# A change to a kernel

A Trainium2 kernel in raw Bass. Each change is traced through the code before it is run; then its result is given, and at the end why.

## The inputs

From the reference program:

~~~python
kernel_name = 'mk_decoder_postln_d2_seqx_r8_1a74d7'
~~~

The reference program's inputs, by name, type and shape:

~~~text
x: float32 [16, 128, 128]
ctx_1024: float32 [16, 128, 128]
mask_Bx1xSxS2_if1: int32 [16, 1, 128, 128]
L0_attn_w_q: float32 [16, 64, 128]
L0_attn_w_k: float32 [16, 64, 128]
L0_attn_w_v: float32 [16, 64, 128]
L0_attn_w_o: float32 [1024, 128]
L0_ffn_weight: float32 [128, 128]
L0_ffn_bias: float32 [128]
L0_ffn_so_conv_w: float32 [32, 4]
L0_ffn_so_conv_b: float32 [32]
L0_ffn_so_gamma: float32 [32]
L0_ffn_so_beta: float32 [32]
L0_ffn_so_lin_w: float32 [128, 32]
L0_ffn_so_lin_b: float32 [128]
L0_ffn_si_conv_w: float32 [32, 4]
L0_ffn_si_conv_b: float32 [32]
L0_ffn_si_gamma: float32 [32]
L0_ffn_si_beta: float32 [32]
L0_ffn_si_lin_w: float32 [128, 32]
L0_ffn_si_lin_b: float32 [128]
L1_attn_Wq: float32 [128, 128]
L1_attn_Wk: float32 [128, 128]
L1_attn_Wv: float32 [128, 128]
L1_attn_Wo: float32 [128, 128]
L1_xattn_Wq: float32 [128, 128]
L1_xattn_bq: float32 [128]
L1_xattn_Wk: float32 [128, 128]
L1_xattn_bk: float32 [128]
L1_xattn_Wv: float32 [128, 128]
L1_xattn_bv: float32 [128]
L1_xattn_Wo: float32 [128, 128]
L1_xattn_bo: float32 [128]
L1_ffn_gate_w: float32 [8, 128]
L1_ffn_gate_b: float32 [8]
L1_ffn_up_w: float32 [8, 408, 128]
L1_ffn_up_b: float32 [8, 408]
L1_ffn_gp_w: float32 [8, 408, 128]
L1_ffn_gp_b: float32 [8, 408]
L1_ffn_down_w: float32 [8, 128, 408]
L1_ffn_down_b: float32 [8, 128]
~~~

## The kernel

This version passes the check below. Parts that the changes do not touch are left out, as marked.

~~~python
from contextlib import ExitStack
import numpy as np
import concourse.bass as bass
from concourse import mybir
F32 = mybir.dt.float32
BF16 = mybir.dt.bfloat16
I32 = mybir.dt.int32
U32 = mybir.dt.uint32
ALU = mybir.AluOpType
ACT = mybir.ActivationFunctionType
AX = mybir.AxisListType
B, S, D = 16, 128, 128
P = 128
# ... lines 14 to 16 left out
HU = 4
NU = H // HU
SEG = HU * S
E, F = 8, 408
FC, FP = 4, F // 4
G = 32
TOPK = 32
C = 8
# ... lines 25 to 28 left out
def need(eng, sem, value):
    if isinstance(value, int) and value <= 0:
        return
    eng.wait_ge(sem, value)
def decoder_program(nc, a, out, upto=99):
    with ExitStack() as ctx:
        def sb(name, shape, dt=F32):
            return ctx.enter_context(nc.sbuf_tensor(name, shape, dt))
# ... lines 37 to 48 left out
        ident = sb("ident", [P, P])
# ... lines 50 to 87 left out
        def layernorm(name, also_time_major=None, out_to=None):
            stats_ready, var_ready, rstd_ready = sem(name + "_stats"), sem(name + "_var"), sem(name + "_rstd")
            x_ready, t_ready, xt_ready = sem(name + "_x"), sem(name + "_t"), sem(name + "_xt")
            with ExitStack() as scope:
                tp = [scope.enter_context(nc.psum_tensor(f"{name}_tp{i}", [P, 4, P], F32)) for i in range(2)]
                block = scope.enter_context(nc.Block())
                @block.vector
                def _(dve):
# ... lines 96 to 101 left out
                    for b in range(B):
                        nc.vector.tensor_scalar(X[:, b, :], RES[:, b, :], moments[:, b, 0:1], rstd[:, b:b + 1],
                                                ALU.subtract, ALU.mult).then_inc(x_ready, 1)
# ... lines 105 to 108 left out
                if out_to is not None:
# ... lines 110 to 112 left out
                    def _(sp):
                        for q in range(4):
                            sp.wait_ge(x_ready, 4 * q + 4)
                            sp.dma_start(rows[:, 4 * q:4 * q + 4, :], X[:, 4 * q:4 * q + 4, :]).then_inc(stored, 16)
                        sp.wait_ge(stored, 16 * 4)
                    return
                @block.tensor
                def _(pe):
                    for q in range(B // 4):
                        need(pe, xt_ready, q - 1)
                        for j in range(4):
                            pe.wait_ge(x_ready, 4 * q + j + 1)
                            ins = nc.tensor.transpose(tp[q % 2][:, j, :], X[:, 4 * q + j, :], ident[:])
                        ins.then_inc(t_ready, 1)
                @block.scalar
                def _(act):
                    for q in range(B // 4):
                        act.wait_ge(t_ready, q + 1)
                        if also_time_major is not None:
                            nc.scalar.copy(also_time_major[:, :, 4 * q:4 * q + 4].rearrange("p t b -> p b t"), tp[q % 2][:])
                        nc.scalar.copy(XT[:, 4 * q:4 * q + 4, :], tp[q % 2][:]).then_inc(xt_ready, 1)
        def attention(name, wide, allowed, WO, ZM=None, WVT=None, QT=None, KT=None, VA=None, jmask=None, umask=None,
# ... lines 135 to 147 left out
            with ExitStack() as scope:
                def lsb(what, shape, dt=F32):
                    return scope.enter_context(nc.sbuf_tensor(f"{name}_{what}", shape, dt))
                def lps(what, shape):
                    return scope.enter_context(nc.psum_tensor(f"{name}_{what}", shape, F32))
                stat = lsb("stat", [P, 2, S] if wide else [P, 2, NU, S])
                Eb = lsb("E", [P, 2, HU, S])
                Pb = lsb("P", [P, 2, HU, S])
# ... lines 156 to 160 left out
                sp = [lps(f"sp{i}", [P, HU, S]) for i in range(2)]
                tp = [lps(f"tp{i}", [P, HU, S]) for i in range(2)]
                op = lps("op", [P, HU, VW])
                otp = lps("otp", [P, 2, S])
                yp = lps("yp", [P, D])
                if wide:
                    zp = lps("zp", [P, SEG])
# ... lines 168 to 183 left out
                block = scope.enter_context(nc.Block())
                @block.gpsimd
                def _(pool):
                    if wide:
                        nc.gpsimd.memset(VS[:, :, :, DV:VW], 1.0).then_inc(ones_ready, 1)
                    def slot(i, j, live):
                        k = 8 * i + j
                        if j % NU == 0 and live(0):
# ... lines 192 to 200 left out
                            else:
                                nc.gpsimd.tensor_tensor(
                                    stat[:, r], QT[:, b, :].unsqueeze(1).to_broadcast([P, NU, S]),
                                    umask[:].unsqueeze(2).to_broadcast([P, NU, S]), ALU.mult).then_inc(stat_ready, 1)
                            if not wide:
                                nc.gpsimd.tensor_tensor(
                                    kx[:, r], KT[:, b, :].unsqueeze(1).to_broadcast([P, HU, S]),
                                    jmask[:].unsqueeze(2).to_broadcast([P, HU, S]), ALU.mult).then_inc(keys_ready, 1)
                            if maskint is not None:
                                nc.gpsimd.tensor_scalar(mb[:, r, :], mi[:, r, :], 0.0, NEG,
                                                        ALU.is_equal, ALU.mult).then_inc(bias_ready, 1)
# ... lines 212 to 222 left out
                def _(pe):
                    if wide:
                        pe.wait_ge(ones_ready, 1)
                    def slot(i, j, live):
# ... lines 227 to 236 left out
                        if live(4) and (wide or u == 3):
                            n = k - 4
                            need(pe, on_ready, n + 1)
                            need(pe, ots_ready, n if wide else (n - 3) // 4 if isinstance(n, int) else 2 * i + j // NU - 1)
                            for m in range(NOT):
                                src = ON[:, j % 2, P * m:P * m + P] if wide else ON[:, (j // NU + 1) % 2, :]
                                ins = nc.tensor.transpose(otp[:, m, :], src, ident[:])
                            ins.then_inc(ot_ready, 1)
                        if live(1):
# ... lines 246 to 248 left out
                            if wide:
                                pe.wait_ge(zs_ready, n + 1)
                                nc.tensor.matmul(sp[(j - 1) % 2][:], stat[:, r, :], zs[:, (j - 1) % 2, :], start=True, stop=False)
                            else:
                                need(pe, keys_ready, 2 * i + (j - 1) // NU + 1)
                                nc.tensor.matmul(sp[(j - 1) % 2][:], stat[:, r, v, :], kx[:, r], start=True, stop=False)
# ... lines 255 to 257 left out
                            nc.tensor.matmul(sp[(j - 1) % 2][:], ident16[:], bias.unsqueeze(1).to_broadcast([P, HU, S]),
# ... lines 259 to 265 left out
                        if live(2):
# ... lines 267 to 269 left out
                            for h in range(HU):
                                ins = nc.tensor.transpose(tp[j % 2][:, h, :], Pb[:, j % 2, h, :], ident[:])
# ... lines 272 to 304 left out
                def _(act):
                    def slot(i, j, live):
                        k = 8 * i + j
                        if wide and live(0):
                            act.wait_ge(z_ready, k + 1)
                            need(act, s_ready, k - 1)
                            nc.scalar.copy(zs[:, j % 2, :], zp[:]).then_inc(zs_ready, 1)
                        if live(2):
# ... lines 313 to 315 left out
                            nc.scalar.copy(PT[:, j % 2], tp[j % 2][:]).then_inc(pt_ready, 1)
# ... lines 317 to 323 left out
                def _(dve):
                    def slot(i, j, live):
# ... lines 326 to 338 left out
                        if live(1):
# ... lines 340 to 342 left out
                            nc.vector.tensor_reduce(mx[:, q, :], sp[q][:], AX.X, ALU.max).then_inc(max_ready, 1)
                            dve.wait_ge(max_ready, n + 1)
                            need(dve, p_ready, n - 1)
                            nc.vector.tensor_tensor(Eb[:, q], sp[q][:], mx[:, q, :].unsqueeze(2).to_broadcast([P, HU, S]),
# ... lines 347 to 353 left out
                        if live(3):
                            n, q = k - 3, (j - 3) % 2
                            dve.wait_ge(pv_ready, n + 1)
                            nc.vector.reciprocal(rl[:, q, :], op[:, :, DV]).then_inc(rl_ready, 1)
                            dve.wait_ge(rl_ready, n + 1)
                            if wide:
                                need(dve, ot_ready, n - 1)
                                o = ON[:, q, :]
                            else:
                                v, bb = (j - 3) % NU, 2 * i + (j - 3) // NU
                                need(dve, ot_ready, bb)
                                o = ON[:, ((j - 3) // NU) % 2, 32 * v:32 * v + 32]
                            nc.vector.tensor_tensor(o.rearrange("p (h d) -> p h d", d=DV), op[:, :, 0:DV],
                                                    rl[:, q, :].unsqueeze(2).to_broadcast([P, HU, DV]),
                                                    ALU.mult).then_inc(on_ready, 1)
                        if live(4) and u == 3:
                            b = 2 * i + (j - 4) // NU
                            dve.wait_ge(y_ready, (4 * b + 4) if wide else (b + 1))
                            nc.vector.tensor_tensor(RES[:, b, :], yp[:], X[:, b, :], ALU.add).then_inc(res_ready, 1)
                            dve.wait_ge(res_ready, b + 1)
                            nc.vector.bn_stats(stats[:, b, :], RES[:, b, :]).then_inc(st_ready, 1)
                    run(dve, slot)
# ... lines 376 to 386 stand in the diff
            ut_landed = [s_(f"ut_landed{i}") for i in range(2)]
            CB = C * B
            NG = B * C * (C - 1) // 2
            first = [sum(B * (C - 1 - r) for r in range(s)) for s in range(C)]
# ... lines 391 to 397 stand in the diff
                    wp = [inner.enter_context(nc.psum_tensor(f"rec_wp{i}", [P, 4, S], F32)) for i in range(4)]
                    block = inner.enter_context(nc.Block())
                    @block.sync
                    def _(sp):
                        sp.dma_start(same[:], a["same"]).then_inc(c_loaded, 16)
                        sp.wait_ge(c_loaded, 16)
# ... lines 404 to 411 stand in the diff
                            for r in range(4):
                                ins = nc.tensor.matmul(wp[q][:, r, :], CTXT[:, 4 * q + r, :], XT[:, 4 * q + r, :],
                                                       start=True, stop=True)
                            ins.then_inc(w0x_ready, 1)
                    @block.scalar
                    def _(act):
                        for q in range(4):
                            act.wait_ge(w0x_ready, q + 1)
# ... lines 420 to 431 stand in the diff
                CF = lsb("CF", [P, 2, 1 + C, B])
                pm = lsb("pm", [P, C, B])
                t0 = lsb("t0", [P, C, B])
                sq = lsb("sq", [P, 2, B])
                gt = lsb("gt", [P, 2, C - 1, B])
# ... lines 437 to 448 stand in the diff
                    for j in range(2):
                        slot(j, j)
                    with eng.Fori(1, NBLK // 2) as i:
                        for j in range(2):
                            slot(2 * i + j, j)
# ... lines 454 to 460 stand in the diff
                        for s in range(C - 1):
                            n = C - 1 - s
                            ins = nc.gpsimd.tensor_tensor(
                                prod[:, j, first[s]:first[s] + B * n].rearrange("p (t b) -> p t b", b=B),
                                XTt[:, bass.ds(C * k + s, 1), :].to_broadcast([P, n, B]),
                                XTt[:, bass.ds(C * k + s + 1, n), :], ALU.mult)
                        ins.then_inc(prod_ready, 1)
# ... lines 468 to 482 stand in the diff
                                                ALU.mult).then_inc(u_ready, 1)
                    blocks(pool, slot)
                @block.sync
                def _(sp):
# ... lines 487 to 493 stand in the diff
                @block.tensor
# ... lines 495 to 522 stand in the diff
                                    ins = nc.tensor.matmul(fgp[:, r, :], XT[:, 4 * q + r, :], XT[:, 4 * q + r, :],
# ... lines 524 to 566 stand in the diff
                                    act.wait_ge(zeroed, 2)
                                nc.scalar.mul(GF[:, 4 * q:4 * q + 4, 0:S], fgp[:], LR).then_inc(far_gram_kept, 1)
                    blocks(act, slot)
                @block.vector
                def _(dve):
                    def slot(k, j):
                        if isinstance(k, int) and k == 0:
                            dve.wait_ge(zeroed, 1)
                            nc.vector.tensor_copy(pm[:, 0, :], W0X[:, :, 0]).then_inc(p_ready, 1)
# ... lines 576 to 583 stand in the diff
                            dve.wait_ge(t0_ready, k)
                            dve.wait_ge(near_ready, k)
                            nc.vector.tensor_tensor(pm[:, 0, :], np_[:, 0, :], t0[:, 0, :], ALU.add).then_inc(p_ready, 1)
                            nc.vector.tensor_tensor(pm[:, 1:C, :], np_[:, 1:C, :], t0[:, 1:C, :], ALU.add).then_inc(pr_ready, 1)
                        dve.wait_ge(gb_kept, k + 1)
                        for s in range(C):
                            n = C - 1 - s
                            dve.wait_ge(y_ready, C * k + s + 1)
                            y = CF[:, j, 1 + s, :]
                            nc.vector.scalar_tensor_tensor(sq[:, s % 2], y, -LR, y, ALU.mult, ALU.mult).then_inc(sq_ready, 1)
                            if n:
                                nc.vector.tensor_tensor(gt[:, s % 2, 0:n], GB[:, j, first[s]:first[s] + B * n].rearrange("p (t b) -> p t b", b=B),
                                                        y.unsqueeze(1).to_broadcast([P, n, B]), ALU.mult).then_inc(gt_ready, 1)
                            dve.wait_ge(sq_ready, C * k + s + 1)
                            decay = lambda to, src, m: nc.vector.scalar_tensor_tensor(
                                to, sq[:, s % 2].unsqueeze(1).to_broadcast([P, m, B]), 1.0, src, ALU.add, ALU.mult)
                            if n:
                                decay(qt[:, s % 2, 0:1], pm[:, s + 1:s + 2, :], 1).then_inc(q_ready, 1)
                            if n > 1:
                                decay(qt[:, s % 2, 1:n], pm[:, s + 2:C, :], n - 1).then_inc(qr_ready, 1)
# ... lines 604 to 606 left out
                            if s:
                                dve.wait_ge(yt_ready, C * k + s)
                                decay(CF[:, j, 0:s + 1, :], CF[:, j, 0:s + 1, :], s + 1).then_inc(fin_ready, 1)
                            else:
                                decay(CF[:, j, 0:1, :], CF[:, 1 - j, 0:1, :], 1).then_inc(fin_ready, 1)
# ... lines 612 to 616 left out
                    nc.vector.reciprocal(RA[:], CF[:, (NBLK - 1) % 2, 0, :]).then_inc(ra_ready, 1)
        def add_recurrence(YT):
            t_ready, res_ready, st_ready = sem("addrec_t_ready"), sem("addrec_res_ready"), sem("addrec_st_ready")
            with ExitStack() as scope:
                tp = [scope.enter_context(nc.psum_tensor(f"addrec_tp{i}", [P, 4, P], F32)) for i in range(2)]
                block = scope.enter_context(nc.Block())
                @block.tensor
                def _(pe):
                    for q in range(B // 4):
                        need(pe, res_ready, q - 1)
                        for j in range(4):
                            ins = nc.tensor.transpose(tp[q % 2][:, j, :], YT[:, 0:S, 4 * q + j], ident[:])
# ... lines 629 to 638 left out
        def narrow_operands(name, WQT, WKT, WVT, keys_from, QT, KT, VA, bias_q=None, bias_k=None, bv_row=None,
# ... lines 640 to 644 left out
            with ExitStack() as scope:
                def lps(what, shape):
                    return scope.enter_context(nc.psum_tensor(f"{name}_{what}", shape, F32))
                qp = [lps(f"qp{i}", [P, 4, S]) for i in range(2)]
                kp = [lps(f"kp{i}", [P, 4, S]) for i in range(2)]
                vp = [lps(f"vp{i}", [P, 4, D]) for i in range(2)]
                block = scope.enter_context(nc.Block())
# ... lines 652 to 675 left out
                def _(act):
                    act.wait_ge(w1_landed, W1_LANDED)
                    for q in range(B // 4):
# ... lines 679 to 682 left out
                        nc.scalar.copy(VA[:, 4 * q:4 * q + 4, :, 0:DH1],
                                       vp[q % 2][:].rearrange("p b (h d) -> p b h d", d=DH1)).then_inc(v_kept, 1)
                @block.vector
                def _(dve):
                    dve.wait_ge(w1_landed, W1_LANDED)
                    for q in range(B // 4):
                        dve.wait_ge(q_ready, q + 1)
                        if bias_q is None:
                            ins = nc.vector.tensor_scalar(QT[:, 4 * q:4 * q + 4, :], qp[q % 2][:], scale, None, ALU.mult)
                        else:
                            ins = nc.vector.tensor_scalar(QT[:, 4 * q:4 * q + 4, :], qp[q % 2][:], bias_q[:, 0:1], scale,
                                                          ALU.add, ALU.mult)
                        ins.then_inc(q_kept, 1)
        def gated_layer():
# ... lines 697 to 701 left out
            with ExitStack() as scope:
                def lsb(what, shape, dt=F32):
                    return scope.enter_context(nc.sbuf_tensor(f"gl_{what}", shape, dt))
# ... lines 705 to 716 left out
                with ExitStack() as inner:
                    xcp = [inner.enter_context(nc.psum_tensor(f"gl_xcp{i}", [G2, 4, S], F32)) for i in range(4)]
                    block = inner.enter_context(nc.Block())
                    @block.gpsimd
                    def _(pool):
                        nc.gpsimd.memset(bhalf[:], -0.5).then_inc(cleared, 1)
                        pool.wait_ge(gl_landed, GL_LANDED)
                        for v in range(2):
                            nc.gpsimd.tensor_scalar(WC[:, G * v:G * v + G], groups[:], convw[:, v:v + 1], None,
                                                    ALU.mult).then_inc(wc_ready, 1)
# ... lines 727 to 745 left out
                    def _(dve):
# ... lines 747 to 756 left out
                        nc.vector.tensor_tensor(bsc[:], brs[:], chan[:, 1:2], ALU.mult).then_inc(sc_ready, 1)
                        dve.wait_ge(sc_ready, 1)
                        nc.vector.tensor_tensor(bms[:], bag[:, 0:1], bsc[:], ALU.mult).then_inc(ms_ready, 1)
# ... lines 760 to 779 left out
                lgp = [scope.enter_context(nc.psum_tensor(f"gl_lgp{i}", [P, 2, D], F32)) for i in range(2)]
                fup = [scope.enter_context(nc.psum_tensor(f"gl_fup{i}", [P, D], F32)) for i in range(2)]
                xtp = scope.enter_context(nc.psum_tensor("gl_xtp", [P, S], F32))
                y2p = scope.enter_context(nc.psum_tensor("gl_y2p", [P, D], F32))
                block = scope.enter_context(nc.Block())
# ... lines 785 to 802 left out
                def _(pe):
                    def slot(b, r, live):
# ... lines 805 to 811 left out
                        if live(1):
# ... lines 813 to 815 left out
                            nc.tensor.transpose(xtp[:], xg[:, 1 - r, :], ident[:]).then_inc(xt_ready, 1)
# ... lines 817 to 822 left out
                def _(act):
                    def slot(b, r, live):
# ... lines 825 to 831 left out
                        if live(1):
                            act.wait_ge(xt_ready, b)
                            need(act, y_ready, b - 1)
                            nc.scalar.copy(xgt[:, 1 - r, :], xtp[:]).then_inc(xt_kept, 1)
                    run(act, slot)
                @block.vector
                def _(dve):
                    def slot(b, r, live):
# ... lines 840 to 850 left out
                        if live(0):
# ... lines 852 to 866 left out
                            nc.vector.tensor_scalar(nrs[:, r, :], rs2[:, r, :], -1.0, None, ALU.mult).then_inc(nr_ready, 1)
# ... lines 868 to 874 left out
                            nc.vector.scalar_tensor_tensor(xg[:, r, :], sel[:, r, 1, :], nrs[:, r, 1:2], X[:, b, :],
                                                           ALU.mult, ALU.mult).then_inc(xg_ready, 1)
                            dve.wait_ge(full_ready, b + 1)
                            nc.vector.scalar_tensor_tensor(t1[:, r, :], sel[:, r, 0, :], nrs[:, r, 0:1], fup[r][:],
                                                           ALU.mult, ALU.mult).then_inc(t1_ready, 1)
# ... lines 880 to 882 left out
        def experts():
            s_ = lambda what: sem(f"moe_{what}")
            (lg_ready, mx_ready, d_ready, e_ready, sum_ready, rc_ready, sc_ready, v8_ready, i8_ready, if_ready,
             den_ready, rden_ready, wt_ready, eq_ready, pr_ready, comb_ready, ct_ready, ct_kept, db_ready, acc_ready,
             cst_ready) = [
                s_(w) for w in ("lg_ready mx_ready d_ready e_ready sum_ready rc_ready sc_ready v8_ready i8_ready "
                                "if_ready den_ready rden_ready wt_ready eq_ready pr_ready comb_ready ct_ready ct_kept "
                                "db_ready acc_ready cst_ready").split()]
            with ExitStack() as scope:
                def lsb(what, shape, dt=F32):
                    return scope.enter_context(nc.sbuf_tensor(f"moe_{what}", shape, dt))
# ... lines 894 to 896 left out
                with ExitStack() as inner:
                    def isb(what, shape, dt=F32):
                        return inner.enter_context(nc.sbuf_tensor(f"moe_{what}", shape, dt))
# ... lines 900 to 913 left out
                    glp = inner.enter_context(nc.psum_tensor("moe_glp", [P, B, E], F32))
                    ctp = [inner.enter_context(nc.psum_tensor(f"moe_ctp{i}", [E, 4, S], F32)) for i in range(2)]
                    dbp = [inner.enter_context(nc.psum_tensor(f"moe_dbp{i}", [P, 4, D], F32)) for i in range(2)]
                    block = inner.enter_context(nc.Block())
# ... lines 918 to 921 left out
                    def _(pe):
# ... lines 923 to 929 left out
                        for q in range(4):
                            need(pe, ct_kept, q - 1)
                            for j in range(4):
                                ins = nc.tensor.transpose(ctp[q % 2][:, j, :], comb[:, 4 * q + j, :], ident[:])
                            ins.then_inc(ct_ready, 1)
                            pe.wait_ge(ct_kept, q + 1)
# ... lines 936 to 940 left out
                    def _(act):
# ... lines 942 to 944 left out
                        for q in range(4):
                            act.wait_ge(ct_ready, q + 1)
                            nc.scalar.copy(combT[:, 4 * q:4 * q + 4, :], ctp[q % 2][:]).then_inc(ct_kept, 1)
                    @block.vector
                    def _(dve):
                        bc = lambda ap: ap.unsqueeze(2).to_broadcast([P, B, E])
# ... lines 951 to 960 left out
                        nc.vector.tensor_tensor(score[:], ee[:], bc(rc[:]), ALU.mult).then_inc(sc_ready, 1)
# ... lines 962 to 975 left out
                        nc.vector.tensor_tensor(wt[:], v8[:, :, 0:2], rden[:].unsqueeze(2).to_broadcast([P, B, 2]),
                                                ALU.mult).then_inc(wt_ready, 1)
                        dve.wait_ge(if_ready, 1)
                        for z in range(2):
                            nc.vector.tensor_tensor(eq[:, z], number[:].unsqueeze(1).to_broadcast([P, B, E]), bc(i8f[:, :, z]),
                                                    ALU.is_equal).then_inc(eq_ready, 1)
                        dve.wait_ge(wt_ready, 1)
                        for z in range(2):
                            dve.wait_ge(eq_ready, z + 1)
                            nc.vector.tensor_tensor(pr[:, z], eq[:, z], bc(wt[:, :, z]), ALU.mult).then_inc(pr_ready, 1)
# ... lines 986 to 997 left out
                gp = [scope.enter_context(nc.psum_tensor(f"moe_gp{i}", [FP, 4, S], F32)) for i in range(2)]
                up = [scope.enter_context(nc.psum_tensor(f"moe_up{i}", [FP, 4, S], F32)) for i in range(2)]
                dn = [scope.enter_context(nc.psum_tensor(f"moe_dn{i}", [P, 4, D], F32)) for i in range(2)]
                block = scope.enter_context(nc.Block())
# ... lines 1002 to 1010 left out
                def _(pe):
                    def slot(q, j, live):
                        k = UN * q + j
                        if live(0):
                            e, f = j // FC, j % FC
                            need(pe, g_kept, k - 1)
                            rhs = XT[:, bass.ds(4 * q, 4), :]
                            nc.tensor.matmul(gp[j % 2][:], GPT[:, e, FP * f:FP * f + FP], rhs, start=True, stop=True).then_inc(g_ready, 1)
                            need(pe, h_ready, k - 1)
                            nc.tensor.matmul(up[j % 2][:], UPT[:, e, FP * f:FP * f + FP], rhs, start=True, stop=True).then_inc(u_ready, 1)
                        if live(2):
# ... lines 1022 to 1025 left out
                            for t in range(4):
                                ins = nc.tensor.matmul(dn[e % 2][:, t, :], hs[:, j % 2, t, :], DWT[:, f, e, :],
                                                       start=(f == 0 and t == 0), stop=(f == FC - 1),
                                                       skip_group_check=True)
# ... lines 1030 to 1032 left out
                def _(act):
                    def slot(q, j, live):
                        k = UN * q + j
                        if live(0):
# ... lines 1037 to 1039 left out
                            nc.scalar.activation(gs[:, j % 2], gp[j % 2][:], ACT.Identity, bias=gb[:, e, f:f + 1]).then_inc(g_kept, 1)
# ... lines 1041 to 1046 left out
                def _(dve):
                    def slot(q, j, live):
                        k = UN * q + j
                        if live(0):
# ... lines 1051 to 1054 left out
                            nc.vector.scalar_tensor_tensor(h0[:, j % 2], up[j % 2][:], ub[:, e, f:f + 1], gs[:, j % 2],
                                                           ALU.add, ALU.mult).then_inc(h_ready, 1)
                        if live(2) and j % FC == 1:
                            e, qq = ((j - 2) // FC) % E, q + (j - 2) // UN
                            dve.wait_ge(dn_ready, k - 1)
                            for t in range(4):
                                b = 4 * qq + t
                                need(dve, sum2_ready, 4 * (E * q + (j - 2) // FC) + t - 3)
                                nc.vector.scalar_tensor_tensor(RES[:, b, :], dn[e % 2][:, t, :], comb[:, b, e:e + 1],
                                                               RES[:, b, :], ALU.mult, ALU.add).then_inc(sum2_ready, 1)
# ... lines 1065 to 1070 left out
        def store_and_stop(src):
            stored = sem("stored_dbg")
            with nc.Block() as block:
                @block.sync
                def _(sp):
                    sp.dma_start(out.rearrange("b t c -> t b c"), src).then_inc(stored, 16)
                    sp.wait_ge(stored, 16)
                    sp.wait_ge(gl_landed, GL_LANDED)
                    sp.wait_ge(w1_landed, W1_LANDED)
                    sp.wait_ge(moe_landed, MOE_LANDED)
        with ExitStack() as l0:
            def lsb(name, shape, dt=F32):
                return l0.enter_context(nc.sbuf_tensor(name, shape, dt))
# ... lines 1084 to 1090 left out
            with ExitStack() as scope:
                zmp = [scope.enter_context(nc.psum_tensor(f"zmp{i}", [P, 4, D], F32)) for i in range(4)]
                block = scope.enter_context(nc.Block())
                @block.sync
                def _(sp):
                    sp.dma_start(WQ0[:], a["wq0"]).then_inc(loaded, 16)
                    sp.dma_start(WK0[:], a["wk0"]).then_inc(loaded, 16)
                    sp.dma_start(XT[:], a["xT"]).then_inc(loaded, 16)
                    sp.dma_start(X[:], a["x"].rearrange("b t c -> t b c")).then_inc(loaded, 16)
                    sp.wait_ge(loaded, 16 * 10)
                    for dst, name in gl_loads:
                        sp.dma_start(dst[:], a[name]).then_inc(gl_landed, 16)
                    sp.wait_ge(lw_cleared, 1)
                    for dst, name in gl_parts:
                        sp.dma_start(dst, a[name]).then_inc(gl_landed, 16)
                    for dst, name in w1_loads:
                        sp.dma_start(dst[:], a[name]).then_inc(w1_landed, 16)
                    for dst, name in moe_loads:
                        sp.dma_start(dst[:], a[name]).then_inc(moe_landed, 16)
# ... lines 1110 to 1114 left out
                def _(act):
                    act.dma_start(WVT0[:], a["wvT0"]).then_inc(loaded, 16)
                    act.dma_start(WO0[:], a["wo0"]).then_inc(loaded, 16)
                    act.dma_start(ident[:], a["ident"]).then_inc(loaded, 16)
                    act.dma_start(ident16[:], a["ident16"]).then_inc(loaded, 16)
                    act.dma_start(causal[:], a["causal"]).then_inc(loaded, 16)
                    act.dma_start(CTXT[:], a["ctxT"]).then_inc(loaded, 16)
                    for q in range(4):
                        act.wait_ge(zm_ready, q + 1)
                        nc.scalar.mul(ZM[:, 4 * q:4 * q + 4, :], zmp[q][:], float(DH0) ** -0.5).then_inc(zms_ready, 1)
                @block.tensor
                def _(pe):
                    pe.wait_ge(loaded, 16 * 10)
                    for q in range(4):
                        for j in range(4):
                            h = 4 * q + j
                            ins = nc.tensor.matmul(zmp[q][:, j, :], WK0[:, h, :], WQ0[:, h, :], start=True, stop=True)
                        ins.then_inc(zm_ready, 1)
            attention("a0", True, causal, WO0, ZM=ZM, WVT=WVT0)
# ... lines 1134 to 1140 stand in the diff
                return store_and_stop(X[:])
            recurrence(XTt, YT)
            add_recurrence(YT)
        if upto == 2:
            return store_and_stop(RES[:])
        layernorm("ln1")
        if upto == 3:
            return store_and_stop(X[:])
        part_ends()
        gated_layer()
        if upto == 4:
            return store_and_stop(RES[:])
        layernorm("ln2")
        if upto == 5:
            return store_and_stop(X[:])
        part_ends()
        with ExitStack() as l1:
            def lsb(name, shape, dt=F32):
                return l1.enter_context(nc.sbuf_tensor(name, shape, dt))
# ... lines 1160 to 1186 left out
def host_layout(inputs):
    n = {k: np.asarray(v) for k, v in inputs.items()}
    c = np.ascontiguousarray
    r = np.arange
    t, s = r(S)[:, None], r(S)[None, :]
    g = {
# ... lines 1193 to 1199 left out
        "ident": np.eye(P, dtype=np.float32),
        "ident16": np.eye(P, dtype=np.float32).astype(mybir.dt.np(BF16)),
        "causal": np.where(s > t, NEG, 0.0).astype(mybir.dt.np(BF16)),
    }
    sb_ = r(C * B)
    g["same"] = np.where(sb_[:, None] % B == sb_[None, :] % B, np.float32(LR), np.float32(0))
    so, si = "L0_ffn_so_", "L0_ffn_si_"
    g["convw"] = c(np.stack([n[so + "conv_w"].reshape(D), n[si + "conv_w"].reshape(D)], 1))
    g["groups"] = (r(D)[:, None] // 4 == r(G)[None, :]).astype(np.float32)
    g["chan"] = c(np.stack([np.concatenate([n[v + w] for v in (so, si)]) for w in ("conv_b", "gamma", "beta")], 1))
# ... lines 1210 to 1212 left out
    g["w1"] = c(np.stack([n["L1_attn_W" + w].T for w in "qkvo"] + [n["L1_xattn_W" + w].T for w in "qkvo"], 1))
    g["window"] = np.where((s > t) | (s < t - 16), NEG, 0.0).astype(mybir.dt.np(BF16))
    g["jmask"] = (r(P)[:, None] % 32 // DH1 == r(HU)[None, :]).astype(np.float32)
    g["umask"] = (r(P)[:, None] // 32 == r(NU)[None, :]).astype(np.float32)
    g["colb"] = c(np.stack([n["L1_xattn_bq"], n["L1_xattn_bk"]], 1))
    g["rowb"] = c(np.stack([n["L1_xattn_bv"], n["L1_xattn_bo"]], 0)[None])
# ... lines 1219 to 1221 left out
    g["number"] = np.tile(r(E).astype(np.float32)[None], (P, 1))
# ... lines 1223 to 1237 left out
~~~

## The check

Each version is built for the chip and then run in the instruction-level simulator with its race detector on. The run must end, and the outputs must be finite and agree with the reference within bounds. A version can fail by a data race, a semaphore race, a deadlock, NaN or inf, wrong values, a read of memory that it has not written, or a refusal by the build. The simulator fills memory that was never written with NaN and refuses most reads of bytes that still belong to an earlier tile. The race detector takes semaphore waits and drains, with what follows from them, as order. Queue order serves between TensorE's matmuls and transposes, except in the row-tile case below; on another engine it does not order a compute instruction's write after an earlier compute instruction's read, whatever the distance. It also counts as data races, when nothing orders them, two engines on one PSUM bank and 32-partition quadrant, reads included; two matmuls from different row tiles of one tiling mode into one bank and quadrant; and two Pool instructions in which different Q7 cores both read or both write the same 16 partitions, the cores being counted from each operand's start partition. A wait on an engine's compute instruction covers its earlier compute instructions. Most reads of SBUF or PSUM bytes last written under another tensor's name are refused, padding included.

## Change 1, to the kernel above

~~~diff
--- before.py
+++ after.py
@@ -376,11 +376,11 @@
         def recurrence(XTt, YT):
             s_ = lambda what: sem(f"rec_{what}")
             w0x_ready, w0x_kept = s_("w0x_ready"), s_("w0x_kept")
-            (far_gram_ready, far_gram_kept, zeroed, xblk_ready, gram_ready, gram_kept, masked_ready, prod_ready,
+            (far_gram_ready, far_gram_kept, zeroed, rp_ready, rpb_ready, xblk_ready, gram_ready, gram_kept, masked_ready, prod_ready,
              gb_ready, gb_kept, far_ready, ct_ready, ct_kept, near_ready, t0_ready, u_ready, ut_ready, ut_kept,
              p_ready, pr_ready, y_ready, yt_ready, sq_ready, gt_ready, q_ready, qr_ready, fin_ready, ra_ready,
              c_loaded) = [s_(w) for w in (
-                 "far_gram_ready far_gram_kept zeroed xblk_ready gram_ready gram_kept masked_ready prod_ready "
+                 "far_gram_ready far_gram_kept zeroed rp_ready rpb_ready xblk_ready gram_ready gram_kept masked_ready prod_ready "
                  "gb_ready gb_kept far_ready ct_ready ct_kept near_ready t0_ready u_ready ut_ready ut_kept "
                  "p_ready pr_ready y_ready yt_ready sq_ready gt_ready q_ready qr_ready fin_ready ra_ready "
                  "c_loaded").split()]
@@ -391,7 +391,7 @@
             with ExitStack() as scope:
                 def lsb(what, shape, dt=F32):
                     return scope.enter_context(nc.sbuf_tensor(f"rec_{what}", shape, dt))
-                W0X = lsb("W0X", [P, B, S + C])
+                W0X = lsb("W0X", [P, B, S + 2 * C])
                 same = lsb("same", [P, CB])
                 lrs = lsb("lrs", [P, P])
                 with ExitStack() as inner:
@@ -404,8 +404,8 @@
                     @block.gpsimd
                     def _(pool):
                         nc.gpsimd.memset(lrs[:], LR)
-                        nc.gpsimd.memset(XTt[:, S:S + 2 * C, :], 0.0)
-                        nc.gpsimd.memset(W0X[:, :, S:S + C], 0.0)
+                        nc.gpsimd.memset(XTt[:, S:S + 3 * C, :], 0.0)
+                        nc.gpsimd.memset(W0X[:, :, S:S + 2 * C], 0.0)
                     @block.tensor
                     def _(pe):
                         for q in range(4):
@@ -420,12 +420,12 @@
                             nc.scalar.copy(W0X[:, 4 * q:4 * q + 4, 0:S], wp[q][:]).then_inc(w0x_kept, 1)
                 def lps(what, shape):
                     return scope.enter_context(nc.psum_tensor(f"rec_{what}", shape, F32))
-                GF = lsb("GF", [P, B, S + C])
+                GF = lsb("GF", [P, B, S + 2 * C])
                 UT = lsb("UT", [P, B, D])
                 xblk = lsb("xblk", [P, 2, CB])
                 prod = lsb("prod", [P, 2, NG])
-                graw = lsb("graw", [P, CB])
-                gm = lsb("gm", [P, 2, CB])
+                graw = [lsb("graw0", [P, 3, CB]), lsb("graw1", [P, 2, CB])]
+                gm = [lsb("gm0", [P, 3, CB]), lsb("gm1", [P, 2, CB])]
                 GB = lsb("GB", [P, 2, NG])
                 cTk = lsb("cTk", [P, 2, D])
                 uTk = lsb("uTk", [P, 2, D])
@@ -437,12 +437,12 @@
                 qt = lsb("qt", [P, 2, C - 1, B])
                 RA = lsb("RA", [P, B])
                 U = lsb("U", [P, C, B])
-                rp = [lps(f"rp{i}", [P, B, C]) for i in range(2)]
-                np_ = lps("np", [P, C, B])
-                gp = lps("gp", [P, CB])
-                gbp = lps("gbp", [P, NG])
-                ctp = lps("ctp", [P, D])
-                utp = lps("utp", [P, D])
+                rp = lps("rp", [P, B, 2 * C])
+                small = lps("small", [P, 3, D])
+                np_ = small[:, 0, :].rearrange("p (t b) -> p t b", b=B)
+                ctp, utp = small[:, 1, :], small[:, 2, :]
+                gp = [lps("gp0", [P, 3, CB]), lps("gp1", [P, 2, CB])]
+                gbp = [lps(f"gbp{i}", [P, NG]) for i in range(2)]
                 fgp = lps("fgp", [P, 4, S])
                 block = scope.enter_context(nc.Block())
                 def blocks(eng, slot):
@@ -454,7 +454,7 @@
                 @block.gpsimd
                 def _(pool):
                     nc.gpsimd.memset(CF[:, 1, 0, :], 1.0).then_inc(zeroed, 1)
-                    nc.gpsimd.memset(GF[:, :, S:S + C], 0.0).then_inc(zeroed, 1)
+                    nc.gpsimd.memset(GF[:, :, S:S + 2 * C], 0.0).then_inc(zeroed, 1)
                     nc.gpsimd.memset(UT[:], 0.0).then_inc(zeroed, 1)
                     def products(k, j):
                         need(pool, gb_ready, k - 1)
@@ -468,15 +468,26 @@
                     def stationary(k, j):
                         nc.gpsimd.tensor_copy(xblk[:, j, :], XTt[:, bass.ds(C * k, C), :].rearrange("p t b -> p (t b)")
                                               ).then_inc(xblk_ready, 1)
+                    products(0, 0)
                     stationary(0, 0)
-                    products(0, 0)
+                    stationary(1, 1)
                     products(1, 1)
+                    products(2, 0)
                     def slot(k, j):
-                        pool.wait_ge(gram_kept, k + 1)
-                        need(pool, near_ready, k - 1)
-                        nc.gpsimd.tensor_tensor(gm[:, j, :], graw[:], same[:], ALU.mult).then_inc(masked_ready, 1)
-                        products(k + 2, j)
-                        stationary(k + 1, 1 - j)
+                        if j == 0:
+                            pool.wait_ge(gram_kept, k + 1)
+                            need(pool, rp_ready, k // 2 if isinstance(k, int) else k // 2)
+                            nc.gpsimd.tensor_tensor(gm[0][:], graw[0][:], same[:].unsqueeze(1).to_broadcast([P, 3, CB]),
+                                                    ALU.mult).then_inc(masked_ready, 1)
+                            pool.wait_ge(gram_kept, k + 2)
+                            need(pool, rpb_ready, k // 2 + 1)
+                            nc.gpsimd.tensor_tensor(gm[1][:], graw[1][:], same[:].unsqueeze(1).to_broadcast([P, 2, CB]),
+                                                    ALU.mult).then_inc(masked_ready, 1)
+                            stationary(k + 2, 0)
+                            stationary(k + 3, 1)
+                        else:
+                            products(k + 2, 1)
+                            products(k + 3, 0)
                         pool.wait_ge(ra_ready, k + 1)
                         need(pool, ut_ready, k)
                         nc.gpsimd.tensor_tensor(U[:], CF[:, j, 1:1 + C, :], RA[:].unsqueeze(1).to_broadcast([P, C, B]),
@@ -487,7 +498,7 @@
                     sp.wait_ge(zeroed, 3)
                     for k in range(NBLK - 1):
                         sp.wait_ge(ut_kept, k + 1)
-                        sp.wait_ge(far_ready, k + 1)
+                        sp.wait_ge(far_ready, k // 2 + 1)
                         sp.dma_start(UT[C * k:C * k + C, :, :], uTk[:, k % 2, :]).then_inc(ut_landed[k % 2], 16)
                     for j in range(2):
                         sp.wait_ge(ut_landed[j], 16 * (NBLK // 2 - j))
@@ -495,28 +506,42 @@
                 def _(pe):
                     def broadcast(k, j):
                         pe.wait_ge(prod_ready, k + 1)
-                        need(pe, gb_kept, k)
-                        nc.tensor.matmul(gbp[:], lrs[:], prod[:, j, :], start=True, stop=True).then_inc(gb_ready, 1)
+                        need(pe, gb_kept, k - 1)
+                        nc.tensor.matmul(gbp[j][:], lrs[:], prod[:, j, :], start=True, stop=True).then_inc(gb_ready, 1)
+                    def grams(k, j):
+                        pe.wait_ge(xblk_ready, k + 1)
+                        need(pe, gram_kept, k - 1)
+                        nc.tensor.matmul(gp[j][:], xblk[:, j, :], XTt[:, bass.ds(C * k + C, (3 - j) * C), :],
+                                         start=True, stop=True).then_inc(gram_ready, 1)
                     broadcast(0, 0)
+                    nc.tensor.matmul(rp[:], ident[:], W0X[:, :, 0:2 * C], start=True, stop=True,
+                                     skip_group_check=True).then_inc(rpb_ready, 1)
                     def slot(k, j):
-                        first_block = isinstance(k, int) and k == 0
-                        if not first_block:
+                        first_pair = isinstance(k, int)
+                        after_a_block = not (first_pair and k == 0)
+                        if after_a_block:
                             pe.wait_ge(fin_ready, C * k)
-                            nc.tensor.transpose(ctp[:], CF[:, 1 - j, 1:1 + C, :].rearrange("p s b -> p (s b)"),
+                            nc.tensor.transpose(ctp, CF[:, 1 - j, 1:1 + C, :].rearrange("p s b -> p (s b)"),
                                                 ident[:]).then_inc(ct_ready, 1)
+                            pe.wait_ge(masked_ready, k)
                             pe.wait_ge(ct_kept, k)
-                            pe.wait_ge(masked_ready, k)
-                            nc.tensor.matmul(np_[:], cTk[:, 1 - j, :], gm[:, 1 - j, :], start=True, stop=True).then_inc(near_ready, 1)
-                        pe.wait_ge(xblk_ready, k + 1)
-                        need(pe, gram_kept, k)
-                        nc.tensor.matmul(gp[:], xblk[:, j, :], XTt[:, bass.ds(C * k + C, C), :].rearrange("p t b -> p (t b)"),
-                                         start=True, stop=True).then_inc(gram_ready, 1)
-                        if not first_block:
+                            nc.tensor.matmul(np_, cTk[:, 1 - j, :], gm[1 - j][:, 0, :], start=True, stop=True).then_inc(near_ready, 1)
+                        if j == 0:
+                            grams(k, 0)
+                        if after_a_block:
                             pe.wait_ge(u_ready, k)
                             need(pe, ut_kept, k - 1)
-                            nc.tensor.transpose(utp[:], U[:].rearrange("p s b -> p (s b)"), ident[:]).then_inc(ut_ready, 1)
-                        broadcast(k + 1, 1 - j)
-                        if first_block:
+                            nc.tensor.transpose(utp, U[:].rearrange("p s b -> p (s b)"), ident[:]).then_inc(ut_ready, 1)
+                        if j == 0:
+                            grams(k + 1, 1)
+                            broadcast(k + 1, 1)
+                            broadcast(k + 2, 0)
+                            if after_a_block:
+                                pe.wait_ge(ut_kept, k)
+                                nc.tensor.matmul(rp[:, :, C:2 * C], uTk[:, 1, :], gm[1][:, 1, :].rearrange("p (t b) -> p b t", b=B),
+                                                 start=False, stop=True, skip_group_check=True).then_inc(rpb_ready, 1)
+                            return
+                        if first_pair:
                             for q in range(4):
                                 need(pe, far_gram_kept, q)
                                 for r in range(4):
@@ -524,43 +549,47 @@
                                                            start=True, stop=True)
                                 ins.then_inc(far_gram_ready, 1)
                             pe.wait_ge(far_gram_kept, 4)
-                        need(pe, t0_ready, k - 1)
-                        ins = nc.tensor.matmul(rp[1 - j][:], ident[:], W0X[:, :, bass.ds(C * k + C, C)], start=True,
-                                               stop=first_block, skip_group_check=True)
-                        if not first_block:
-                            pe.wait_ge(ut_landed[1 - j], 16 * ((k + 1) // 2) if isinstance(k, int) else 8 * (k - j) + 16 * j)
+                        pe.wait_ge(t0_ready, k)
+                        ins = nc.tensor.matmul(rp[:], ident[:], W0X[:, :, bass.ds(C * k + C, 2 * C)], start=True,
+                                               stop=False, skip_group_check=True)
+                        if not first_pair:
+                            for half_ in ut_landed:
+                                pe.wait_ge(half_, 8 * (k - 1))
                             for b in range(B):
-                                ins = nc.tensor.matmul(rp[1 - j][:, b, :], UT[:, b, :], GF[:, b, bass.ds(C * k + C, C)],
-                                                       start=False, stop=b == B - 1, skip_group_check=True)
+                                ins = nc.tensor.matmul(rp[:, b, :], UT[:, b, :], GF[:, b, bass.ds(C * k + C, 2 * C)],
+                                                       start=False, stop=False, skip_group_check=True)
                         ins.then_inc(far_ready, 1)
+                        pe.wait_ge(ut_kept, k)
+                        nc.tensor.matmul(rp[:], uTk[:, 0, :], gm[0][:, 1:3, :].rearrange("p h (t b) -> p b (h t)", b=B),
+                                         start=False, stop=True, skip_group_check=True).then_inc(rp_ready, 1)
                     blocks(pe, slot)
                 @block.scalar
                 def _(act):
                     def keep_gb(k, j):
                         act.wait_ge(gb_ready, k + 1)
-                        nc.scalar.copy(GB[:, j, :], gbp[:]).then_inc(gb_kept, 1)
+                        nc.scalar.copy(GB[:, j, :], gbp[j][:]).then_inc(gb_kept, 1)
                     keep_gb(0, 0)
                     def slot(k, j):
                         first_block = isinstance(k, int) and k == 0
                         if not first_block:
                             act.wait_ge(ct_ready, k)
-                            nc.scalar.copy(cTk[:, 1 - j, :], ctp[:]).then_inc(ct_kept, 1)
+                            nc.scalar.copy(cTk[:, 1 - j, :], ctp).then_inc(ct_kept, 1)
                         for s in range(C):
                             act.wait_ge(p_ready, C * k + s + 1)
                             nc.scalar.activation(CF[:, j, 1 + s, :], pm[:, s, :], ACT.Sigmoid).then_inc(y_ready, 1)
                             act.wait_ge(y_ready, C * k + s + 1)
                             nc.scalar.copy(YT[:, bass.ds(C * k + s, 1), :], CF[:, j, 1 + s:2 + s, :]).then_inc(yt_ready, 1)
-                            if s == 1:
-                                act.wait_ge(gram_ready, k + 1)
-                                need(act, masked_ready, k)
-                                nc.scalar.copy(graw[:], gp[:]).then_inc(gram_kept, 1)
-                            if s == 2 and not first_block:
+                            if s == 0 and not first_block:
                                 act.wait_ge(ut_ready, k)
                                 need(act, ut_landed[1 - j], 16 * ((k - 1) // 2) if isinstance(k, int) else 8 * (k - j) + 16 * j - 16)
-                                nc.scalar.copy(uTk[:, 1 - j, :], utp[:]).then_inc(ut_kept, 1)
+                                nc.scalar.copy(uTk[:, 1 - j, :], utp).then_inc(ut_kept, 1)
+                            if j == 0 and s in (1, 2):
+                                act.wait_ge(gram_ready, k + s)
+                                need(act, masked_ready, k + s - 2)
+                                nc.scalar.copy(graw[s - 1][:], gp[s - 1][:]).then_inc(gram_kept, 1)
                             if s == 4:
                                 keep_gb(k + 1, 1 - j)
-                        if first_block:
+                        if isinstance(k, int) and j == 1:
                             for q in range(4):
                                 act.wait_ge(far_gram_ready, q + 1)
                                 if q == 0:
@@ -576,8 +605,11 @@
                             nc.vector.tensor_copy(pm[:, 1:C, :], W0X[:, :, 1:C].rearrange("p b t -> p t b")).then_inc(pr_ready, 1)
                         else:
                             dve.wait_ge(fin_ready, C * k)
-                            dve.wait_ge(far_ready, k)
-                            nc.vector.tensor_tensor(t0[:], rp[j][:].rearrange("p b t -> p t b"),
+                            if j == 0:
+                                dve.wait_ge(rp_ready, k // 2)
+                            else:
+                                dve.wait_ge(rpb_ready, (k + 1) // 2)
+                            nc.vector.tensor_tensor(t0[:], rp[:, :, C * j:C * j + C].rearrange("p b t -> p t b"),
                                                     CF[:, 1 - j, 0:1, :].to_broadcast([P, C, B]), ALU.mult).then_inc(t0_ready, 1)
                             need(dve, u_ready, k - 1)
                             nc.vector.reciprocal(RA[:], CF[:, 1 - j, 0, :]).then_inc(ra_ready, 1)
@@ -1134,7 +1166,7 @@
         if upto == 0:
             return store_and_stop(RES[:])
         with ExitStack() as l0:
-            XTt = l0.enter_context(nc.sbuf_tensor("XTt", [P, S + 2 * C, B], F32))
+            XTt = l0.enter_context(nc.sbuf_tensor("XTt", [P, S + 3 * C, B], F32))
             YT = l0.enter_context(nc.sbuf_tensor("YT", [P, S, B], F32))
             layernorm("ln0", also_time_major=XTt[:, 0:S, :])
             if upto == 1:
~~~

### Trace

1. Hunks in diff order.
   - Semaphores: `rp_ready` and `rpb_ready` are added to both lists at the same position.
   - `W0X`, `GF`: width S+2C = 144. `XTt`: S+3C = 152 rows, with the matching memsets widened.
   - `graw`, `gm`: become pairs [P,3,128] and [P,2,128].
   - PSUM: one `rp` [P,16,16] (1024 B). `small` [P,3,128] (1536 B) holds `np_`, `ctp` and `utp`. `gp0` is 1536 B, `gp1` 1024 B, two `gbp` are 1792 B each, `fgp` is 2048 B.
   - Pool: prologue reordered; even slots mask two grams and copy two stationaries, odd slots make two products.
   - Sync: `far_ready` is awaited at k//2+1.
   - PE: grams and broadcasts in pairs; far, near-far and `rpb` matmuls accumulate into `rp`.
   - ACT: `uTk` kept at s=0, grams kept at s=1 and s=2 of even slots, far gram after slot 1.
   - DVE: t0 waits for `rp_ready` or `rpb_ready`.

2. Bounds, with NBLK = 16 (S/C). `grams(14,0)` reads rows 120..144, `grams(15,1)` 128..144. `stationary(17,1)` reads 136..144. At slot 15, `products(18,0)` starts at 144 and needs at most 152, equal to S+3C. The far reads at k=15 use columns 128..144 of `W0X` and `GF`. All fit, and each padded region is written by `memset(XTt[:, S:S + 3 * C, :], 0.0)` and its two companions.

3. Legality of operands. `gp[0]` takes 3·128 = 384 columns from 24·16 = 384, and `rp` takes 256. All are below 512 and each destination is smaller than a bank. The rhs of the grams is now three-dimensional while the output is [3,128] or [2,128]; the earlier `np_[:]` [C,B] against a flat `gm` shows the builder accepting equal counts of different shape. SBUF growth is 512·3 + 2048 + 1536 = 5120 B; the total cannot be formed from the printed lines.

4. Could the new order stall? First trips:
   - PE prologue: `broadcast(0,0)` waits for `prod_ready` 1, which Pool issues first. The `rp` seed raises `rpb_ready` to 1.
   - PE slot 0: `grams(0,0)` and `grams(1,1)` need `xblk_ready` 1 and 2, both from the prologue. `broadcast(1)` needs `prod_ready` 2; `broadcast(2)` needs 3 and `gb_kept` 1, from `keep_gb(0, 0)`.
   - Pool `products(2,0)` needs `gb_ready` 1, already due.
   - Pool slot 0: `gram_kept` 1 and 2 come from ACT slot 0 at s=1 and s=2; `rpb_ready` 1 is met.
   - DVE slot 1 waits for `rpb_ready` (1+1)//2 = 1. PE slot 1 needs `masked_ready` 1, then `u_ready` 1.
   - The far-gram loop is drained by ACT after its slot 1, whose wait for `gb_ready` 3 at s=4 is met by a broadcast already issued. Then `rp_ready` reaches 1 for DVE slot 2.
   - PE slot 2: `rpb` waits for `ut_kept` 2, from ACT slot 2 at s=0, which needs `ut_ready` 2, issued earlier in the same PE slot. DVE slot 3 then meets `rpb_ready` 2.
   - Middle trip k=8: grams need `gram_kept` 7 and 8, both from slot 6's pair. Last pair: `products(17)` and `products(18)` need `gb_ready` 16 and 17; PE slot 14 issues broadcasts 15 and 16, making 17.
   No cycle appears.

5. Does `rp` conflict between DVE and PE? In slot 2 DVE reads `rp[:, :, 0:C]` after `rp_ready` 1, while PE later writes the upper half. That PE write waits for `ut_kept` 2. ACT's copy at s=0 sits behind `p_ready` 17, which DVE raises after `dve.wait_ge(t0_ready, k)`. So the t0 read is finished first. The new start matmul in slot 3 is held by `pe.wait_ge(t0_ready, k)`. This bank is ordered.

6. Accumulation in `rp`: the identity matmul with `start=True` covers all 256 columns, and the later ones use `start=False`. The seed for pair 0 is used by slot 1 without accumulation, which matches a history of only block 0 being multiplied by `gm[1 - j]` in `np_`. Nothing is cleared by a second group in this bank.

7. The `small` bank. `np_`, `ctp` and `utp` were separate PSUM tensors and are now columns of one 1536 B tensor, over the same 128 partitions. The Trainium skill's PSUM page states that two engines on one bank and quadrant collide even at disjoint columns, reads included. So every pair among PE writes, ACT reads and DVE reads of it needs an order.
   - `ctp` write, then ACT `copy(cTk[:, 1 - j, :], ctp)`, then PE `pe.wait_ge(ct_kept, k)` before `np_`. Ordered.
   - `np_` write, then DVE waits for `near_ready` k. Ordered.
   - `utp` write against DVE's `np_` reads: is there a wait?

8. Slot k=1, traced.
   - DVE: `t0` is computed; `reciprocal(RA[:], ...)` raises `ra_ready` to 1; then `dve.wait_ge(t0_ready, k)`, `dve.wait_ge(near_ready, k)`, and two adds read `np_[:, 0, :]` and `np_[:, 1:C, :]`.
   - Pool slot 0: `pool.wait_ge(ra_ready, k + 1)` is met by that reciprocal; `U` is written and `u_ready` becomes 1.
   - PE: the `np_` matmul raises `near_ready` to 1; j=1 skips `grams`; `pe.wait_ge(u_ready, k)` passes on 1; `need(pe, ut_kept, k - 1)` is 0; `transpose(utp, ...)` writes `small`.
   Nothing PE awaits follows the adds: `u_ready` comes from the reciprocal, which DVE issues before them. No `p_ready` or `pr_ready` wait stands on PE before the transpose. PE may therefore write `utp` while DVE reads `np_`, in all four quadrants.

9. A second pair: ACT at s=0 reads `utp` after `p_ready` 9, `y_ready` 9 and `ut_ready` 1. `p_ready` 9 is raised by the first add only; the second, reading `np_[:, 1:C, :]`, raises `pr_ready`, which ACT has not awaited there. ACT and DVE reads of `small` are unordered too. The same happens at every k from 1 to 15.

10. Would allocation separate the three views? Each [P,128] slice is 512 B, contiguous in one tensor. Beginning on a bank, 1536 B stays in that bank. The old PSUM list fits eight banks at one bank per tensor, the new one fits seven, consistent with whole-bank placement.

11. Remaining places. `gp` and `gbp` are double-buffered, with `gram_kept` and `gb_kept` waits at k-1 before reuse. `gm[0]` is rewritten at Pool slot 2 only after `rp_ready` 1, and `gm[1]` after `rpb_ready` 2. `uTk` reuse is behind `ut_landed`, and the DMA's `far_ready` wait precedes its write of `UT`. These close.

12. Weighing: no deadlock or bound fault was found, and values would be right in a serial order. The unordered `small` accesses in slot 1 hold on any schedule for a detector that takes waits and drains, with what follows from them, as order. The forecast is a data race on the PSUM bank of `small`, first between DVE's reads of `np_` and PE's transpose into `utp` or ACT's read of it.

Verdict before the run: it fails with a data race (chance of passing: 5 in 100).

### Result

The version failed with a data race.

~~~text
PsumBankConflict: PSUM bank conflict (core 0): DVE READ(rec_small) and the earlier PE WRITE(rec_small) both use PSUM bank 1, partitions 0-31, and nothing orders them: the earlier instruction is PE instruction #1241 and engine DVE is only synchronized with PE instructions through #1240.
Prior Instruction I-1754 :  PE Matmult wait:S[rec_u_ready]>=1 out=[dt.float32@rec_small_set+256:[[384, 128], [1, 128]]] in=[dt.float32@ident_set:[[128, 128], [1, 128]], dt.float32@rec_U_set:[[128, 128], [1, 128]]] start_tensor_calc=True stop_tensor_calc=True is_transpose=True tile_size=(128, 128) tile_position=(0, 0)  update:S[rec_ut_ready]++1
Current Instruction I-2385 : DVE TensorTensor wait:S[rec_near_ready]>=1 out=[dt.float32@rec_pm_set:[[128, 128], [1, 16]]] in=[dt.float32@rec_small_set:[[384, 128], [1, 16]], dt.float32@rec_t0_set:[[128, 128], [1, 16]]] op=AluOpType.add  update:S[rec_p_ready]++1
~~~

## Trying a fix

Steps 7 and 8 found it: I-1754 is PE's `utp` transpose after `rec_u_ready` 1, and I-2385 is DVE's first `np_` add, both on bank 1. Step 9's ACT and DVE pair shares it. A bank of its own for `np_` cures both.

~~~diff
--- before.py
+++ after.py
@@ -439,7 +439,7 @@
                 U = lsb("U", [P, C, B])
                 rp = lps("rp", [P, B, 2 * C])
-                small = lps("small", [P, 3, D])
-                np_ = small[:, 0, :].rearrange("p (t b) -> p t b", b=B)
-                ctp, utp = small[:, 1, :], small[:, 2, :]
+                np_ = lps("np", [P, C, B])[:]
+                small = lps("small", [P, 2, D])
+                ctp, utp = small[:, 0, :], small[:, 1, :]
                 gp = [lps("gp0", [P, 3, CB]), lps("gp1", [P, 2, CB])]
                 gbp = [lps(f"gbp{i}", [P, NG]) for i in range(2)]
~~~

DVE alone reads the new bank, and `fin_ready` holds PE's next `np_` write. In `small`, `ct_kept` separates ACT's `ctp` read from PE's `utp` write, and `fin_ready`, through `y_ready`, separates ACT's `utp` read from the next `ctp` write. The list grows from seven banks to eight, exactly full, as the old list was. A later fault hidden by this early stop remains the main risk; recounting the `rp` and gram waits found none. Chance of passing: 88 in 100.

The patched version passed the check.

The run confirms that eight PSUM tensors fit and that no later fault was hidden, in the simulator; the patched version was not run on a chip. The patch cures the fault: `np_` has its own bank, and the printed waits order PE and ACT on the two tiles left in `small`. It gives up the spare bank and the merging of `np_` with `ctp` and `utp`; the paired grams and the shared `rp` stay.

## Why change 1 failed

The deciding rule comes from the check and from the Trainium skill's PSUM page: two engines on one bank and quadrant need an order even at disjoint columns, reads included.

Before change 1 the transpose and the adds stood in the same order, with no PE wait on the adds, but `np` and `utp` were separate PSUM tensors, and that alone kept them apart.

The fault could show on a chip: per the PSUM page, overlapping accesses raise `PSUM_COLLISION` and colliding reads mostly return wrong data. Whether these two accesses overlap in time on a chip was not tested.

The trace in hindsight. The forecast was right. Step 8 decided it: it named the very pair of the message and the reason, that `u_ready` follows only the reciprocal.

Step 10 inferred one bank for the tensor; the message confirms bank 1 for `rec_small`. Step 9's second pair, ACT's read of `utp` against DVE's second add, follows from the printed waits but is not named by the message; the patched version separates those banks too. Step 3 inferred from the earlier `np_` matmul that the builder accepts the grams' differing operand shapes, and the run got past the build.

To carry over. When separate PSUM tensors are merged into one bank to save space, list every pair of different engines whose accesses touch the same 32-partition quadrant of it and find an order for each, by a wait or by what follows from other waits, since disjoint columns do not exempt them; waits that sufficed for separate banks may not.
